# A change to a kernel

A Trainium2 kernel in raw Bass. Each change is traced through the code before it is run; then its result is given, and at the end why.

## The kernel

This version passes the check below. Parts that the changes do not touch are left out, as marked.

~~~python
from contextlib import ExitStack
import concourse.bass as bass
from concourse import mybir
F32 = mybir.dt.float32
F32R = mybir.dt.float32r
BF16 = mybir.dt.bfloat16
U32 = mybir.dt.uint32
I32 = mybir.dt.int32
ALU = mybir.AluOpType
ACT = mybir.ActivationFunctionType
AX = mybir.AxisListType
P = 128
BATCH, SEQ, DIM = 4, 1024, 128
TILES = SEQ // P
ALL = BATCH * TILES
HALF = 512
# ... lines 17 to 28 left out
TOP = 2
UNROLL = 8
HALVES = 2
FULL_NB = TOP * ALL // HALVES - (EXPERTS - 1)
# ... lines 33 to 40 stand in the diff
HEAD_COLS = DIM + 2 * EXPERTS
# ... lines 42 to 48 stand in the diff
    def __init__(self, eng, sem, base=0):
        self.eng, self.sem, self.base, self.n = eng, sem, base, 0
    def __call__(self, ins):
        self.n += 1
        ins.then_inc(self.sem, 1)
        self.eng.wait_ge(self.sem, self.base + self.n)
def row_moments(dve, link, stats, mean, spread, work, tiles, spread_twice=None):
    even, odd = stats[:, 0:tiles, 1], stats[:, 0:tiles, 4]
    link(dve.tensor_tensor(mean, even, odd, ALU.add))
    link(dve.tensor_tensor(work, even, odd, ALU.subtract))
# ... lines 59 to 75 left out
    both = k["x_dev"][:, plain.start:twice.stop]
# ... lines 77 to 79 left out
    both = slice(plain.start, twice.stop)
# ... lines 81 to 97 left out
def setup_phase(nc, d, k):
    with ExitStack() as ctx, ExitStack() as phase:
        def sb(name, shape, dt=F32):
            return ctx.enter_context(nc.sbuf_tensor(name, shape, dt))
        sems = []
        def sem(name):
            sems.append(ctx.enter_context(nc.semaphore(name)))
# ... lines 105 to 109 left out
        vec_rows = ctx.enter_context(nc.psum_tensor("vec_rows", [P, HALF], F32))
        small_turned = ctx.enter_context(nc.psum_tensor("small_turned", [P, HALF], F32))
        row_numbers = ctx.enter_context(nc.psum_tensor("row_numbers", [P, HALF], F32))
# ... lines 113 to 123 left out
        gate_ps, weight_ps = (ctx.enter_context(nc.psum_tensor(n, [P, HALF], F32)) for n in ("gate_ps", "weight_ps"))
# ... lines 125 to 129 left out
        block = phase.enter_context(nc.Block())
        @block.sync
        def _(sp):
            sp.dma_start(k["x"][:, 0:TILES * DIM].rearrange("p (n e) -> p n e", e=DIM),
                         d["x"][0].rearrange("(n p) e -> p n e", p=P)).then_inc(x_in, 16)
            for i, name in enumerate(("ln1_g", "ln1_b", "ln2_g", "ln2_b")):
                sp.dma_start(k["ln_cols"][:, i:i + 1], d[name].rearrange("(p a) -> p a", a=1)).then_inc(col_in, 16)
# ... lines 137 to 149 left out
        def _(act):
# ... lines 151 to 155 left out
            gains, biases = (k["ln_cols"][:, i:i + 1] for i in (2, 3))
# ... lines 157 to 159 left out
            act.copy(plain_w[:, 0:DIM], small_turned[:, 0:DIM])
            act.wait_ge(row_zero, 1)
            act.copy(constant_row[:, P - 1:P], k["ln_cols"][:, 1:2]).then_inc(row_done, 1)
            act.wait_ge(gates_full, 1)
            act.copy(gained_w[:, DIM + EXPERTS:], gate_ps[:, 0:EXPERTS])
            act.copy(k["gate_bias"][:, :], gate_ps[:, EXPERTS:2 * EXPERTS]).then_inc(gates_done, 1)
            act.wait_ge(folded_full, 1)
            act.copy(plain_w[:, DIM:DIM + EXPERTS], gate_ps[:, 2 * EXPERTS:3 * EXPERTS]).then_inc(folded_done, 1)
            act.wait_ge(folded_done, 1)
            act.activation(gained_w[:, 0:DIM + EXPERTS], plain_w[:, 0:DIM + EXPERTS], ACT.Identity, scale=k["ln_cols"][:, 0:1]).then_inc(gained_done, 1)
            act.wait_ge(weights_full, 1)
            act.copy(k["head_w"][:, :], weight_ps[:, 0:HEAD_COLS]).then_inc(copied, 1)
        @block.gpsimd
        def _(pool):
            pool.memset(k["ident"][:, :], 0.0).then_inc(ident_zero, 1)
            pool.memset(k["mask"][:, :], 0.0).then_inc(ident_zero, 1)
            pool.wait_ge(ident_zero, 2)
            pool.affine_select(out=k["ident"][:, :], in_=k["ident"][:, :], compare_op=ALU.not_equal, fill=1.0,
# ... lines 178 to 190 left out
            pool.tensor_tensor(centring[:, :], centring[:, :], k["ident"][:, :], ALU.add).then_inc(centring_done, 1)
            pool.affine_select(out=folding[:, :], in_=k["ident"][:, :], compare_op=ALU.not_equal, fill=-1.0,
# ... lines 193 to 200 left out
        def _(dve):
            dve.memset(ones_row[:, :], 1.0).then_inc(ones_done, 1)
            dve.wait_ge(ident_done, 1)
            dve.tensor_copy(k["ident16"][:, :], k["ident"][:, :]).then_inc(ident16_done, 1)
# ... lines 205 to 212 left out
            for t in range(TILES):
                dve.tensor_scalar(k["a_z"][:, t, :], k["x"][:, t * DIM:(t + 1) * DIM], k["a_mean"][:, t:t + 1], k["a_rstd"][:, t:t + 1],
                                  ALU.subtract, ALU.mult)
# ... lines 216 to 230 left out
            for i in range(RING):
# ... lines 232 to 234 left out
        def _(pe):
            pe.wait_ge(ident_done, 1)
            pe.wait_ge(small_in, 32)
            pe.transpose(small_turned[:, 0:DIM], small_raw[:, 0, :], k["ident"][:, :])
            pe.transpose(small_turned[:, DIM:DIM + EXPERTS], small_raw[0:EXPERTS, 1, :],
                         k["ident"][0:EXPERTS, 0:EXPERTS]).then_inc(small_full, 1)
# ... lines 241 to 260 left out
def attention_phase(nc, d, k):
# ... lines 262 to 269 left out
    with ExitStack() as ctx, ExitStack() as phase:
        def sb(name, shape, dt=F32):
            return ctx.enter_context(nc.sbuf_tensor(name, shape, dt))
        sems = []
        def sem(name):
            sems.append(ctx.enter_context(nc.semaphore(name)))
# ... lines 276 to 296 left out
        banks = [ctx.enter_context(nc.psum_tensor(f"a_bank{i}", [P, HALF], F32)) for i in range(RINGS)]
        o_acc = ctx.enter_context(nc.psum_tensor("a_o_acc", [P, SEQ], F32))
# ... lines 299 to 311 left out
        def score_units():
            def one(j, q0, q1):
                step = heads_in(q1 - q0)
# ... lines 315 to 323 left out
        def max_units():
            for qt in range(TILES):
                w = (qt + 1) * P
                for part, (k0, k1) in enumerate(((0, min(w, HALF)), (HALF, w)) if w > HALF else ((0, w),)):
                    step = heads_in(k1 - k0) if qt else 2
# ... lines 329 to 630 left out
        def _(act):
# ... lines 632 to 640 left out
            def empty_z(u, tiles):
                src = u.next()
                u.wait_full(act)
                act.copy(zT[:, tiles[0] * P:(tiles[-1] + 1) * P], src[:, 0:len(tiles) * P]).then_inc(u.free(), 1)
            def projected(u, t):
# ... lines 646 to 648 left out
                act.copy(v_next[:, t, :, :].rearrange("p h s -> p (h s)"), src[:, 2 * DIM:3 * DIM]).then_inc(u.free(), 1)
                return u.n
            def values(u, made):
                for n in made:
                    u.wait_emptied(act, n)
                act.copy(v1[:, :, :, 0:HD], v_next[:, :, :, :]).then_inc(v_ready, 1)
            def empty(u, dst):
                src = u.next()
                u.wait_full(act)
                act.copy(dst, src[:, :]).then_inc(u.free(), 1)
# ... lines 659 to 663 left out
            def empty_out(G):
                act.wait_ge(weighed, G + 1)
                act.copy(oT[:, :], o_acc[:, :]).then_inc(o_free, 1)
# ... lines 667 to 723 left out
        def _(pool):
# ... lines 725 to 736 left out
            def stack_keys(nb, g):
# ... lines 738 to 742 left out
                pool.tensor_tensor(ks[:, :, :, 2 * HD:3 * HD].bitcast(F32R), key, ks[:, :, :, 0:HD], ALU.subtract)
                pool.tensor_copy(ks[:, :, :, HD:2 * HD], ks[:, :, :, 0:HD]).then_inc(stack_ready, 1)
            def stack_queries(nb, g):
# ... lines 746 to 751 left out
                pool.tensor_tensor(qs[:, :, :, HD:2 * HD].bitcast(F32R), query, qs[:, :, :, 0:HD], ALU.subtract)
# ... lines 753 to 807 left out
        def _(dve):
# ... lines 809 to 818 left out
            def token_norm(link, nb):
                dve.wait_ge(dev_ready, 2 * nb)
                link(dve.reciprocal(rstd[:, :], dev[:, :]))
                for t in range(TILES):
                    ins = dve.tensor_scalar(z[:, t, :], x_tile(nb, t), mean[:, t:t + 1], rstd[:, t:t + 1], ALU.subtract, ALU.mult)
# ... lines 824 to 860 left out
            def stack_first(link):
# ... lines 862 to 866 left out
                dve.tensor_tensor(ks[:, :, :, 2 * HD:3 * HD].bitcast(F32R), key, ks[:, :, :, 0:HD], ALU.subtract)
                dve.tensor_tensor(qs[:, :, :, HD:2 * HD].bitcast(F32R), query, qs[:, :, :, 0:HD], ALU.subtract)
# ... lines 869 to 877 left out
            def shift(u, link, g, n, made):
# ... lines 879 to 884 left out
                dve.scalar_tensor_tensor(out=lo.bitcast(F32R), in0=maxima[:, mine, :, 0], scalar=-1.0, in1=hi,
                                         op0=ALU.mult, op1=ALU.subtract).then_inc(shift_ready, 1)
# ... lines 887 to 967 left out
            before = link.n
            for b in range(BATCH - 1):
                link, u = Link(dve, link_sem, before + b * LINKS_BATCH), Units(b, UNITS_BEFORE)
# ... lines 971 to 975 left out
            link, u = Link(dve, link_sem, before + b * LINKS_BATCH), Units(b, UNITS_BEFORE)
# ... lines 977 to 988 left out
def moe_phase(nc, d, k, name, first_time, out_dram=None, first_half=0):
# ... lines 990 to 993 left out
    CHUNKS = 3 * EXPERTS
    RAWS = 12
    FACTOR_PARTS = CH * DIM // HALF
# ... lines 997 to 1004 stand in the diff
    SUMS_FROM, BACK_AFTER, ADDS_FROM, ADDS_PAIR = 18, HALF_NB + 12, HALF_NB + 7, 3
    with ExitStack() as ctx, ExitStack() as phase:
        def sb(n, shape, dt=F32):
            return ctx.enter_context(nc.sbuf_tensor(f"{name}_{n}", shape, dt))
        sems = []
        def sem(n):
            sems.append(ctx.enter_context(nc.semaphore(f"{name}_{n}")))
            return sems[-1]
        def pair(n):
            return [ctx.enter_context(nc.psum_tensor(f"{name}_{n}{i}", [P, HALF], F32)) for i in range(2)]
# ... lines 1015 to 1030 left out
        at_block = staged[:, 0:NB * ZONES * EXPERTS].rearrange("p (n e) -> p n e", e=ZONES * EXPERTS)
        expert_sum, zone, code_of = sb("expert_sum", [P, NB]), sb("zone", [P, NB]), sb("code_of", [P, NB])
        expert_of = sb("expert_of", [1, NB], I32)
        row_of32, row_of = sb("row_of32", [P, TOP, ALL]), sb("row_of", [P, TOP, ALL], U32)
        first_at = sb("first_at", [P, ALL])
# ... lines 1036 to 1052 stand in the diff
        gate, up, out = pair("gate"), pair("up"), pair("out")
        inner_turn = out
        t_turn, y_ps = (ctx.enter_context(nc.psum_tensor(f"{name}_{n}", [P, HALF], F32)) for n in ("t_turn", "y_ps"))
        tally = [t_turn, y_ps]
        raw_in = [sem(f"raw_in{i}") for i in range(RAWS)]
# ... lines 1058 to 1069 left out
        sent, scattered = (k[n, name] for n in ("sent", "scattered"))
        if not first_time:
            sems.extend(sent)
            sems.extend(scattered)
        loaded = [sem(f"loaded{i}") for i in range(UNROLL)]
        t_turned, t32_ready, goes_ready, t_hi_ready, t_lo_ready, gate_full, up_full, inner_turned, y_full, y_ready = (
            sem(n) for n in ("t_turned", "t32_ready", "goes_ready", "t_hi_ready", "t_lo_ready", "gate_full", "up_full",
                             "inner_turned", "y_full", "y_ready"))
        silu_ready, inner_ready, innerT_ready = (
            [sem(f"{n}{i}") for i in range(2)] for n in ("silu_ready", "inner_ready", "innerT_ready"))
# ... lines 1080 to 1086 left out
        KEPT = UNITS * P // HALF
# ... lines 1088 to 1090 left out
        block = phase.enter_context(nc.Block(no_gpsimd_drain=first_time))
# ... lines 1092 to 1111 left out
        def _(sp):
# ... lines 1113 to 1117 left out
            for c in range(CHUNKS if first_time else 0):
                e, mat, _ = chunk(c)
                if c >= RAWS:
                    sp.wait_ge(weight_full, c - RAWS + 1)
                if mat == 2:
                    ins = sp.dma_start(raw[c % RAWS][:, :], d["down_proj"][e])
                else:
                    ins = sp.dma_start(raw[c % RAWS][:, :].rearrange("p (n h) -> p n h", h=DIM),
                                       d[("gate_proj", "up_proj")[mat]][e].rearrange("(n p) h -> p n h", p=P))
                ins.then_inc(raw_in[c % RAWS], 16)
            def load(n):
                sp.dma_start(t_rows[n % UNROLL][:, :], sent_rows[n * P:(n + 1) * P, :]).then_inc(loaded[n % UNROLL], 16)
            def keep_weights(piece):
                i, n = divmod(piece, KEPT)
                cols = slice(n * HALF, (n + 1) * HALF)
                sp.dma_start(k["weights"][i][:, cols].bitcast(F32), prepared[i][:, cols].bitcast(F32)).then_inc(weights_kept, 16)
            def kept_by(n):
                return KEPT * len(prepared) * (n - UNROLL) // (NB - UNROLL)
            def bring_back(a):
                sp.wait_ge(x_summed, SUM_PARTS)
                for i, s in enumerate(scattered):
                    sp.wait_ge(s, scattered_by((HALF_NB, NB)[a], i))
# ... lines 1140 to 1148 left out
            sp.wait_ge(sent[0], 16 * SENT)
            for n in range(UNROLL):
# ... lines 1151 to 1154 left out
            for n in range(UNROLL, NB):
                if n == FULL_NB:
                    sp.wait_ge(sent[1], 16 * SENT)
                sp.wait_ge(goes_ready, n - UNROLL + 1)
# ... lines 1159 to 1164 left out
            if first_time:
                sp.wait_ge(weights_kept, 16 * KEPT * len(prepared))
                for i, s in enumerate(scattered):
                    sp.wait_ge(s, scattered_by(NB, i))
# ... lines 1169 to 1182 left out
        def _(pe):
            def turn_weight(c):
                pe.wait_ge(raw_in[c % RAWS], 16 * (c // RAWS + 1))
# ... lines 1186 to 1189 left out
                for j in range(BLOCKS):
                    mm = pe.transpose(out[c % 2][:, j * P:(j + 1) * P], raw[c % RAWS][:, j * P:(j + 1) * P], k["ident"][:, :])
                mm.then_inc(weight_full, 1)
            def head(a):
                def turn_group(g):
# ... lines 1195 to 1198 left out
                    for t in range(GTOK):
                        mm = pe.transpose(gate[g % 2][:, t * P:(t + 1) * P], norm[g % 2][:, t * DIM:(t + 1) * DIM], k["ident"][:, :])
# ... lines 1201 to 1203 left out
                for i, g in enumerate(mine):
# ... lines 1205 to 1208 left out
                    for j in range(PAIRS):
                        if q:
                            pe.wait_ge(product_free, PAIRS * (q - 1) + j + 1)
                        for t in range(2):
                            at = (2 * j + t) * P
                            mm = pe.matmul(up[j][:, t * HEAD_COLS:(t + 1) * HEAD_COLS], normT[g % 2][:, at:at + P], k["head_w"][:, :],
# ... lines 1215 to 1236 left out
            if first_time:
                pe.wait_ge(factors_in, 32)
                for i in range(FACTOR_PARTS):
# ... lines 1240 to 1243 left out
                    for j in range(HALF // DIM):
                        at = i * HALF + j * DIM
                        mm = pe.transpose(out[i % 2][:, j * P:(j + 1) * P], staged[:, at:at + DIM], k["ident"][:, :])
# ... lines 1247 to 1250 left out
                pe.wait_ge(down_taken, DOWNS)
                pe.wait_ge(early_ready, 1)
            else:
                count(1)
# ... lines 1255 to 1261 stand in the diff
                pe.matmul(to[:, :], t_hi[i][:, :], w_hi[w][:, cols], start=False, stop=False)
                return pe.matmul(to[:, :], t_hi[i][:, :], w_lo[w][:, cols], start=False, stop=True)
            def turn_inner(b):
                p = b % 2
                pe.wait_ge(inner_ready[p], b // 2 + 1)
                if b >= 2:
                    pe.wait_ge(innerT_ready[p], b // 2)
                for ib in range(BLOCKS):
                    mm = pe.transpose(inner_turn[p][:, ib * P:(ib + 1) * P], inner[p][:, ib * P:(ib + 1) * P], k["ident"][:, :])
# ... lines 1271 to 1281 left out
                mm.then_inc(y_full, 1)
            def expert(b):
                if b == FULL_NB:
                    pe.wait_ge(table_ready, 1)
# ... lines 1286 to 1308 stand in the diff
                turn_inner(b)
                down(b - 1, experts.pop(b - 1))
            down(NB - 1, experts.pop(NB - 1))
        @block.scalar
        def _(act):
# ... lines 1314 to 1337 left out
            def weight_high(c):
                _, mat, cols = chunk(c)
                act.wait_ge(weight_full, c + 1)
                if mat == 2:
                    act.copy(w_down[:, cols], out[c % 2][:, :]).then_inc(down_taken, 1)
                else:
                    act.copy(w_hi[mat][:, cols], out[c % 2][:, :]).then_inc(weight_hi, 1)
            def head(a):
# ... lines 1346 to 1350 left out
                for i, g in enumerate(mine):
                    act.wait_ge(turn_full, g - GROUPS_BEFORE + 1)
                    act.activation(normT[g % 2][:, :], gate[g % 2][:, :], ACT.Identity, bias=k["ident"][:, P - 1:P],
# ... lines 1354 to 1360 left out
                if a and first_time:
                    for i in range(FACTOR_PARTS):
                        act.wait_ge(factors_turned, i + 1)
                        act.activation(k["uvT"][:, i * HALF:(i + 1) * HALF], out[i % 2][:, :], ACT.Identity, scale=MSG_SCALE).then_inc(factors_kept, 1)
# ... lines 1365 to 1375 left out
            if first_time:
                act.activation(k["uv"][:, :], staged[:, :], ACT.Identity, scale=MSG_SCALE).then_inc(factors_scaled, 1)
            keep_rows(1)
            act.wait_ge(gap_ready, 1)
# ... lines 1380 to 1399 stand in the diff
                act.activation(silu[p][:, :], gate[p][:, :], ACT.Silu).then_inc(silu_ready[p], 1)
                if b:
                    copy_turned(b - 1)
            copy_turned(NB - 1)
# ... lines 1404 to 1407 left out
        def _(pool):
# ... lines 1409 to 1412 left out
            def centre(g):
                mine = slice(g * GTOK, (g + 1) * GTOK)
                pool.tensor_tensor(by_tile(h, g), by_tile(k["x"], g), over_row(k["x_mean"][:, mine]), ALU.subtract).then_inc(y_part, 1)
# ... lines 1416 to 1421 left out
                    pool.wait_ge(y_part, g + 1)
                    pool.tensor_tensor(by_tile(h, g), by_tile(h, g), over_row(k["x_rstd"][:, plain:plain + GTOK]), ALU.mult).then_inc(y_done, 1)
            def send(a, j):
                t, n = j // TOP, j % TOP
# ... lines 1426 to 1435 stand in the diff
            else:
                plain_half()
                pool.wait_ge(places_ready, 1)
                pool.wait_ge(norm_kept, HALF_GROUPS)
                for j in range(SENT):
# ... lines 1441 to 1452 stand in the diff
                        pool.wait_ge(added, PAIRS * (GROUPS_ALL - GROUPS_BEFORE))
                    from_col = GROUPS_BEFORE * COLS + part * SUM_COLS
                    cols = slice(from_col, from_col + SUM_COLS)
                    pool.tensor_tensor(k["x"][:, cols], k["x"][:, cols], h[:, cols], ALU.add).then_inc(x_summed, 1)
        @block.vector
        def _(dve):
# ... lines 1459 to 1469 left out
            def weight_low(c):
                e, mat, cols = chunk(c)
                dve.wait_ge(weight_hi, c - DOWNS + 1)
                dve.tensor_tensor(w_lo[mat][:, cols], out[c % 2][:, :], w_hi[mat][:, cols].bitcast(F32), ALU.subtract).then_inc(weight_free, 1)
            def head(a):
                for i, g in enumerate(groups(a)):
# ... lines 1476 to 1479 left out
                    for j in range(PAIRS):
# ... lines 1481 to 1483 left out
                        product = up[j][:, 0:2 * HEAD_COLS].rearrange("p (t e) -> p t e", e=HEAD_COLS)
# ... lines 1485 to 1531 left out
            def choose(a):
# ... lines 1533 to 1536 left out
                pick_first(others, values, second[:, mine], first_at[:, mine])
# ... lines 1538 to 1558 left out
            def blocks_of(a, counts):
# ... lines 1560 to 1565 left out
                link(dve.tensor_tensor(place[:, :, :], counts[:, :, :], tile_counts, ALU.subtract))
# ... lines 1567 to 1581 left out
            def placed(a, upto):
                fulls = parts[:, 0, :]
                if a:
                    dve.tensor_tensor(place[:, :, :], place[:, :, :], over_tiles(open_rows[:, :]), ALU.add)
                    link(dve.scalar_tensor_tensor(out=firsts[:, 2, :], in0=upto, scalar=half_blocks[:, 0:1], in1=fulls, op0=ALU.add, op1=ALU.subtract))
                    dve.tensor_scalar(beyond[:, :, :], place[:, :, :], float(P), None, ALU.is_ge)
                    link(dve.scalar_tensor_tensor(out=jump[:, :], in0=firsts[:, 2, :], scalar=-1.0, in1=firsts[:, 1, :], op0=ALU.add, op1=ALU.subtract))
                else:
                    flat_parts = parts[:, :, :].rearrange("p n e -> p (n e)")
                    link(dve.tensor_tensor(firsts[:, 0:2, :].rearrange("p n e -> p (n e)"), upto, flat_parts, ALU.subtract))
                    dve.scalar_tensor_tensor(out=beyond[:, :, :], in0=over_tiles(fulls), scalar=float(P), in1=place[:, :, :], op0=ALU.mult, op1=ALU.is_le)
                    link(dve.tensor_tensor(jump[:, :], firsts[:, 1, :], upto[:, 0:EXPERTS], ALU.subtract))
# ... lines 1594 to 1609 left out
            def early_table():
                bounds = [P, FULL_NB, EXPERTS]
                link(dve.tensor_copy(k["numbers"][:, :], tally[0][:, 2 * FLAT:2 * FLAT + NB]))
                numbers = k["numbers"][:, 0:FULL_NB].unsqueeze(2).broadcast_to(bounds)
                link(dve.tensor_tensor(at_block[:, 0:FULL_NB, 0:EXPERTS], numbers, firsts[:, 0, :].unsqueeze(1).broadcast_to(bounds), ALU.is_ge))
                link(dve.tensor_reduce(expert_sum[:, 0:FULL_NB], at_block[:, 0:FULL_NB, 0:EXPERTS], AX.X, ALU.add))
                dve.tensor_scalar(k["early_code"][:, :], expert_sum[:, 0:FULL_NB], -1.0, float(EXPERTS + 1), ALU.mult, ALU.add)
                dve.tensor_scalar(k["early_expert"][:, :], expert_sum[0:1, 0:FULL_NB], -1.0, None, ALU.add).then_inc(early_ready, 1)
            def table_sums():
                made = slice(FULL_NB, NB)
                bounds = [P, NB - made.start, ZONES * EXPERTS]
# ... lines 1621 to 1626 left out
            def table_codes():
                made = slice(FULL_NB, NB)
# ... lines 1629 to 1653 left out
                carry(upto)
                early_table()
            late_scales()
            head(1)
# ... lines 1658 to 1679 stand in the diff
                if n:
                    dve.wait_ge(first_added, t + 1)
                g, t_in = divmod(at, GTOK)
                dve.scalar_tensor_tensor(out=xs, in0=landing(a, g)[:, ds((TOP * t_in + n) * DIM, DIM)], scalar=(share, ratio)[n][:, ds(t, 1)],
# ... lines 1684 to 1687 left out
            def add_beside(n):
# ... lines 1689 to 1694 left out
                    add_choice(0, t + 1, t + 1, 0)
                else:
                    add_choice(0, t + place_in - 1, t + place_in - 1, 1)
                    if first_time and t + place_in >= 2:
# ... lines 1699 to 1709 stand in the diff
                    dve.wait_ge(inner_turned, b - 1)
                dve.tensor_tensor(inner[p][:, :], silu[p][:, :], up[p][:, :], ALU.mult).then_inc(inner_ready[p], 1)
                if b >= 2:
                    result(b - 2)
# ... lines 1714 to 1726 left out
            for b in (NB - 2, NB - 1):
# ... lines 1728 to 1743 left out
def message_phase(nc, k):
# ... lines 1745 to 1760 left out
    COUNT_AT, SENT_FROM, SENDS_EACH = 2, 4, 3
    with ExitStack() as ctx, ExitStack() as phase:
        def sb(n, shape, dt=F32):
            return ctx.enter_context(nc.sbuf_tensor(f"m_{n}", shape, dt))
        sems = []
        def sem(n):
            sems.append(ctx.enter_context(nc.semaphore(f"m_{n}")))
            return sems[-1]
        def ps(n, width):
            return ctx.enter_context(nc.psum_tensor(f"m_{n}", [P, width], F32))
# ... lines 1771 to 1782 left out
        v1T_hi, v1T_lo, v2T_hi, v2T_lo = (sb(n, [P, HALF], F32R) for n in ("v1T_hi", "v1T_lo", "v2T_hi", "v2T_lo"))
# ... lines 1784 to 1789 left out
        head_norm, head_normT = flat_z[:, 0:HALF], flat_z[:, HALF:2 * HALF]
# ... lines 1791 to 1796 left out
        at_block = flat_z[:, 3 * ROUTE:3 * ROUTE + FULL_NB * EXPERTS].rearrange("p (n e) -> p n e", e=EXPERTS)
        expert_sum = flat_z[:, 5 * ROUTE:5 * ROUTE + FULL_NB]
# ... lines 1799 to 1807 left out
        best, second, open_rows, half_blocks, firsts = (k[n] for n in ("best", "second", "open_rows", "half_blocks", "firsts"))
        f_ps = [ps(f"f_ps{s}", SEQ) for s in range(2)]
        v2_ps, v1_ps = ps("v2_ps", HALF), ps("v1_ps", HALF)
        unit = [ps(f"unit{i}", HALF) for i in range(2)]
# ... lines 1812 to 1830 left out
        scattered = k["scattered", "f1"]
        sems.extend(scattered)
# ... lines 1833 to 1837 left out
        block = phase.enter_context(nc.Block())
# ... lines 1839 to 1872 left out
        def _(sp):
            for to, of in ((slice(0, RANK), slice(RANK, P)), (slice(RANK, P), slice(0, RANK))):
                sp.dma_start(swapped_uv[to, :], k["uv"][of, :]).then_inc(factors_swapped, 16)
            def swap(m, p):
# ... lines 1877 to 1879 left out
                sp.dma_start(dst[RANK:P, HALF:SEQ].bitcast(F32), src[0:RANK, HALF:SEQ].bitcast(F32)).then_inc(swapped[p], 16)
# ... lines 1881 to 1895 left out
            for i, s in enumerate(scattered):
                sp.wait_ge(s, scattered_by(NB, i))
# ... lines 1898 to 1916 left out
        def _(pe):
            def turn_z(b):
                for i in range(2):
# ... lines 1920 to 1922 left out
                    for t in range(4):
                        mm = pe.transpose(unit[i][:, t * P:(t + 1) * P], z[:, 4 * i + t, :], k["ident"][:, :])
                    mm.then_inc(z_full, 1)
            def factors(m, p, b, c):
# ... lines 1927 to 1929 left out
                for i in range(2):
                    if not (isinstance(m, int) and m < 3):
                        pe.wait_ge(msg_added, 2 * (m - 3) + i + 1)
                    cols = slice(i * HALF, (i + 1) * HALF)
# ... lines 1934 to 1936 left out
            def head_turn(m, i):
                pe.wait_ge(uv_taken, 2 * m + 1)
                pe.wait_ge(head_normed, i + 1)
                for j in range(STEPS[i][1] - STEPS[i][0]):
                    mm = pe.transpose(unit[0][:, j * P:(j + 1) * P], head_norm[:, j * DIM:(j + 1) * DIM], k["ident"][:, :])
# ... lines 1942 to 1955 left out
            def by_token(m):
                pe.wait_ge(uv_taken, 2 * m + 2)
                for t in range(TILES):
                    for a in range(2):
                        rows = slice(a * RANK, (a + 1) * RANK)
                        to, part = unit[a][:, t * RANK:(t + 1) * RANK], tile_of(uv32[rows, :], t)
                        if t:
                            mm = pe.transpose(to, part, k["ident"][rows, rows])
# ... lines 1964 to 2086 left out
        def _(act):
# ... lines 2088 to 2091 left out
            def high_z(b):
                for i in range(2):
                    act.wait_ge(z_full, 2 * b + i + 1)
                    act.copy(permuted(zT_hi[:, :], i), natural(unit[i][:, :])).then_inc(zT_high, 1)
            def empty_factors(m, p):
                if not first(m):
                    act.wait_ge(lo_ready, m)
                for i in range(2):
# ... lines 2100 to 2102 left out
                    act.copy(own_hi[p][:, cols], unit[i][:, :]).then_inc(uv_taken, 1)
            def empty_tokens(m, p):
                for i in range(2):
                    act.wait_ge(tok_full, 2 * m + i + 1)
                    act.copy(tok[p][:, i, :, :].rearrange("p t r -> p (t r)"), unit[i][:, :]).then_inc(tok_taken, 1)
            def swap_high(m, p):
                act.wait_ge(uv_taken, 2 * m + 2)
                act.copy(swap_hi[p][0:RANK, :], uv32[RANK:P, :])
                act.copy(swap_hi[p][RANK:P, HALF:SEQ], uv32[0:RANK, HALF:SEQ]).then_inc(high_swapped, 1)
# ... lines 2112 to 2118 left out
            def high_targets(n):
# ... lines 2120 to 2122 left out
                act.copy(v2T_hi[:, :], v2_ps[:, :]).then_inc(v2_high, 1)
            def high_sources(n, g):
                act.wait_ge(p1_done, 2 * n + g + 1)
                cols = slice(g * 2 * P, (g + 1) * 2 * P)
                act.copy(v1T_hi[:, cols], v1_ps[:, cols]).then_inc(v1_high, 1)
# ... lines 2128 to 2195 left out
        def _(pool):
            def low_factors(m, p):
                pool.wait_ge(uv_taken, 2 * m + 2)
                pool.tensor_tensor(own_lo[p][:, :], uv32[:, :], own_hi[p][:, :].bitcast(F32), ALU.subtract).then_inc(lo_ready, 1)
# ... lines 2200 to 2216 left out
            def plain_rows(g):
# ... lines 2218 to 2220 left out
                pool.tensor_tensor(own, xs, over_row(k["x_mean"][:, mine]), ALU.subtract).then_inc(plain_part, 1)
# ... lines 2222 to 2227 left out
            def send(j):
                t, choice = divmod(j, TOP)
                pool.wait_ge(places_ready, 1)
                pool.wait_ge(rows_kept, t // 2 + 1)
                pool.indirect_dma_start(k["sent_rows", "f2"][:, :], bass.IndirectOffsetOnAxis(ap=k["early_rows"][:, choice, t:t + 1], axis=0),
                                        rows0[:, t, :], None).then_inc(k["sent", "f2"][0], 16)
# ... lines 2234 to 2250 left out
        def _(dve):
# ... lines 2252 to 2276 left out
            def normalise(b):
# ... lines 2278 to 2282 left out
                for t in range(TILES):
                    n = b * TILES + t
                    ins = dve.tensor_scalar(z[:, t, :], k["x"][:, n * DIM:(n + 1) * DIM], means[:, n:n + 1], rstds[:, n:n + 1],
                                            ALU.subtract, ALU.mult)
                    if t % 4 == 3:
                        ins.then_inc(z_ready, 1)
            def low_z(b):
                for i in range(2):
                    dve.wait_ge(zT_high, 2 * b + i + 1)
                    dve.tensor_tensor(permuted(zT_lo[:, :], i), natural(unit[i][:, :]), permuted(zT_hi[:, :].bitcast(F32), i),
                                      ALU.subtract).then_inc(zT_ready, 1)
            def weights(m, c, p):
# ... lines 2295 to 2299 left out
                dve.tensor_tensor(w_lo[p][:, :], src, w_hi[p][:, :].bitcast(F32), ALU.subtract).then_inc(w_ready, 1)
            def turn(n, j, s):
# ... lines 2302 to 2306 left out
            def empty_targets(n):
                dve.wait_ge(v2_high, n + 1)
                dve.tensor_tensor(v2T_lo[:, :], v2_ps[:, :], v2T_hi[:, :].bitcast(F32), ALU.subtract).then_inc(v2_taken, 1)
            def empty_sources(n, g):
                dve.wait_ge(v1_high, 2 * n + g + 1)
                cols = slice(g * 2 * P, (g + 1) * 2 * P)
                dve.tensor_tensor(v1T_lo[:, cols], v1_ps[:, cols], v1T_hi[:, cols].bitcast(F32), ALU.subtract).then_inc(v1_taken, 1)
# ... lines 2314 to 2324 left out
            def add_to_x(b):
                for i in range(2):
                    dve.wait_ge(msg_full, 2 * b + i + 1)
                    x4 = k["x"][:, b * TILES * DIM + i * HALF:b * TILES * DIM + (i + 1) * HALF]
# ... lines 2329 to 2377 left out
            def route_second():
                pick_first(other, second[:, 0:EARLY], first_at[:, :])
# ... lines 2380 to 2393 left out
            def route_blocks(upto_tile):
                rows_of = upto_tile[:, EARLY - 1, :]
                dve.tensor_copy(blocks_int[:, :], rows_of)
                link(dve.tensor_tensor(place, upto_tile, tile_counts, ALU.subtract))
# ... lines 2398 to 2403 left out
            def route_firsts():
# ... lines 2405 to 2412 left out
                link(dve.tensor_tensor(firsts[:, 0:2, :].rearrange("p n e -> p (n e)"), upto, flat_parts, ALU.subtract))
# ... lines 2414 to 2416 left out
                link(dve.tensor_tensor(jump[:, :], firsts[:, 1, :], upto[:, 0:EXPERTS], ALU.subtract))
# ... lines 2418 to 2429 left out
            def early_table():
                bounds = [P, FULL_NB, EXPERTS]
                numbers = k["numbers"][:, 0:FULL_NB].unsqueeze(2).broadcast_to(bounds)
# ... lines 2433 to 2440 left out
            def body(b, c, n, p):
                taken = taken_step(b, c)
                turn(n, 0, 0)
                if not first(n):
                    empty_targets(n - 1)
                turn(n, 0, 1)
# ... lines 2447 to 2459 left out
                for s in range(2):
                    turn(n, 1, s)
# ... lines 2462 to 2465 left out
                for s in range(2):
                    turn(n, 2, s)
# ... lines 2468 to 2500 left out
                for s in range(2):
                    turn(n, 3, s)
# ... lines 2503 to 2518 left out
def hybrid_kernel(nc, d, out):
    def allocate(ctx, k, shapes):
        for name, (shape, dt) in shapes.items():
            k[name] = ctx.enter_context(nc.sbuf_tensor(name, shape, dt))
    k = {"back_rows": nc.dram_tensor("back_rows", (DUMP + RING * TOP * P, DIM), F32, kind="Internal").ap()}
    k["weights"] = [nc.dram_tensor(f"weights_{n}", (P, UNITS * P), F32 if n == "down" else F32R, kind="Internal").ap()
                    for n in ("gate_hi", "up_hi", "gate_lo", "up_lo", "down")]
    for name in ("f1", "f2"):
        k["sent_rows", name] = nc.dram_tensor(f"{name}_sent_rows", (NB * P, ROW), F32, kind="Internal").ap()
# ... lines 2528 to 2534 stand in the diff
                            "head_w": ([P, HEAD_COLS], F32), "gate_bias": ([P, EXPERTS], F32),
                            "x_mean": ([P, ALL], F32), "x_away": ([P, ALL], F32), "x_work": ([P, ALL // HALVES], F32),
                            "x_dev": ([P, 2 * ALL], F32), "x_rstd": ([P, 2 * ALL], F32),
                            "below": ([P, P], F32), "ones": ([P, P], F32), "sent_to": ([P, ALL], F32)})
        with ExitStack() as attention:
            allocate(attention, k, {"ident16": ([P, P], BF16), "mask": ([P, P], BF16),
                                    "w_qkv": ([P, 3 * DIM], F32), "w_o": ([P, DIM], F32),
                                    "ln_rows": ([P, 4 * HD], F32), "bo_rows": ([P, DIM], F32),
                                    "clear_rows": ([P, RING, ROW], F32),
# ... lines 2544 to 2551 left out
        allocate(whole, k, {"uv": ([P, CH * DIM], F32), "uvT": ([P, CH * P], F32),
                            "ratio": ([P, ALL], F32), "share": ([P, ALL], F32),
                            "best": ([P, ALL], F32), "second": ([P, ALL], F32),
                            "open_rows": ([P, EXPERTS], F32), "half_blocks": ([P, 1], F32),
                            "firsts": ([P, ZONES, EXPERTS], F32), "numbers": ([P, NB], F32),
                            "early_code": ([P, FULL_NB], F32), "early_expert": ([1, FULL_NB], I32),
# ... lines 2558 to 2583 left out
~~~

## The check

Each version is built for the chip and then run in the instruction-level simulator with its race detector on. The run must end, and the outputs must be finite and agree with the reference within bounds. A version can fail by a data race, a semaphore race, a deadlock, NaN or inf, wrong values, a read of memory that it has not written, or a refusal by the build. The simulator fills memory that was never written with NaN and refuses most reads of bytes that still belong to an earlier tile. The race detector takes semaphore waits and drains, with what follows from them, as order. Queue order serves between TensorE's matmuls and transposes, except in the row-tile case below; on another engine it does not order a compute instruction's write after an earlier compute instruction's read, whatever the distance. It also counts as data races, when nothing orders them, two engines on one PSUM bank and 32-partition quadrant, reads included; two matmuls from different row tiles of one tiling mode into one bank and quadrant; and two Pool instructions in which different Q7 cores both read or both write the same 16 partitions, the cores being counted from each operand's start partition. A wait on an engine's compute instruction covers its earlier compute instructions. Most reads of SBUF or PSUM bytes last written under another tensor's name are refused, padding included.

## Change 1, to the kernel above

~~~diff
--- before.py
+++ after.py
@@ -33,8 +33,9 @@
 HALF_NB = TOP * ALL // HALVES + EXPERTS - 1
 NB = TOP * ALL + EXPERTS - 1
 RING = 4
-RESULTS = 10
-GOES = 16
+SCATTERS = 10
+RESULTS = 26
+GOES = 32
 ROW = DIM + 2
 DUMP = TOP * ALL * P
 CLEARED = range(0, NB, RING)
@@ -42,7 +43,7 @@
 ZONES = 3
 EARLY_SENDS = 32
 def scattered_by(blocks, i):
-    return 16 * len(range(i, blocks, RESULTS))
+    return 16 * len(range(i, blocks, SCATTERS))
 def ds(start, size):
     return bass.DynSlice(start, size)
 class Link:
@@ -997,8 +998,9 @@
     HALF_TILES = ALL // HALVES
     FLAT = HALF_TILES * EXPERTS
     SENT = TOP * HALF_TILES
-    LEAD, SENDS_EACH = 8, 2
+    SEND_FROM, SCATTER_FROM, EACH = 4, 20, 2
     PAIRS = GTOK // 2
+    AHEAD, TURNS = 2, 3
     GROUPS_BEFORE = first_half * HALF_GROUPS
     SUM_COLS = ALL * DIM // (2 * GROUPS_ALL)
     SUM_PARTS = 2 * (GROUPS_ALL - GROUPS_BEFORE)
@@ -1036,17 +1038,19 @@
         best, second = k["best"], k["second"]
         ratio, share = k["ratio"], k["share"]
         raw = [k[n][:, i * HALF:(i + 1) * HALF] for n in ("uv", "uvT") for i in range(FACTOR_PARTS)]
-        raw += [sb(f"raw{i}", [P, HALF])[:, :] for i in range(RAWS - len(raw))]
+        own_raw = [sb(f"raw{i}", [P, HALF])[:, :] for i in range(RAWS - len(raw))]
+        raw += own_raw
         w_hi, w_lo = ([sb(f"w_{part}{i}", [P, UNITS * P], F32R) for i in range(2)] for part in ("hi", "lo"))
         w_down = sb("w_down", [P, UNITS * DIM])
         t_rows = [sb(f"t_rows{i}", [P, ROW]) for i in range(UNROLL)]
         goes_to = [sb(f"goes_to{i}", [P, 1], U32) for i in range(GOES)]
-        t32 = [sb(f"t32{i}", [P, P]) for i in range(2)]
-        t_hi, t_lo = ([sb(f"{n}{i}", [P, P], F32R) for i in range(2)] for n in ("t_hi", "t_lo"))
+        t32 = [sb(f"t32{i}", [P, P]) for i in range(TURNS)]
+        t_hi, t_lo = ([sb(f"{n}{i}", [P, P], F32R) for i in range(TURNS)] for n in ("t_hi", "t_lo"))
         silu = [sb(f"silu{i}", [P, HALF]) for i in range(2)]
         inner = [sb(f"inner{i}", [P, HALF]) for i in range(2)]
         innerT = [sb(f"innerT{i}", [P, HALF]) for i in range(2)]
-        y_rows = [sb(f"y_rows{i}", [P, DIM]) for i in range(RESULTS)]
+        y_rows = [r[:, i * DIM:(i + 1) * DIM] for r in own_raw for i in range(HALF // DIM)]
+        y_rows += [sb(f"y_rows{i}", [P, DIM])[:, :] for i in range(RESULTS - len(y_rows))]
         sent_rows, back_rows = k["sent_rows", name], k["back_rows"]
         flat_rows = [r[:, :, :].rearrange("p t e -> p (t e)") for r in rows]
         norm, normT = inner, silu
@@ -1255,7 +1259,9 @@
                 pe.wait_ge(weights_in, 16 * PIECES * len(prepared))
             def turn_rows(b):
                 pe.wait_ge(loaded[b % UNROLL], 16 * (b // UNROLL + 1))
-                pe.transpose(t_turn[:, 0:P], t_rows[b % UNROLL][:, 0:DIM], k["ident"][:, :]).then_inc(t_turned, 1)
+                if b >= 2:
+                    pe.wait_ge(t32_ready, b - 1)
+                pe.transpose(t_turn[:, (b % 2) * P:(b % 2 + 1) * P], t_rows[b % UNROLL][:, 0:DIM], k["ident"][:, :]).then_inc(t_turned, 1)
             def products(to, w, e, i):
                 cols = ds(e * INTER, INTER)
                 pe.matmul(to[:, :], t_lo[i][:, :], w_hi[w][:, cols], start=True, stop=False)
@@ -1286,23 +1292,23 @@
                 src = k["early_expert"] if b < FULL_NB else expert_of
                 return pe.value_load(src[0:1, b:b + 1], min_val=0, max_val=EXPERTS - 1)
             experts = {0: expert(0)}
-            turn_rows(0)
+            for b in range(AHEAD):
+                turn_rows(b)
             for b in range(NB):
                 p, e = b % 2, experts[b]
                 if b >= 2:
                     turn_inner(b - 2)
                 if b >= 3:
                     down(b - 3, experts.pop(b - 3))
-                if b + 1 < NB:
-                    pe.wait_ge(t32_ready, b + 1)
-                    turn_rows(b + 1)
+                if b + AHEAD < NB:
+                    turn_rows(b + AHEAD)
                 pe.wait_ge(t_lo_ready, b + 1)
                 if b >= 2:
                     pe.wait_ge(silu_ready[p], b // 2)
-                products(gate[p], 0, e, p).then_inc(gate_full, 1)
+                products(gate[p], 0, e, b % TURNS).then_inc(gate_full, 1)
                 if b >= 2:
                     pe.wait_ge(inner_ready[p], b // 2)
-                products(up[p], 1, e, p).then_inc(up_full, 1)
+                products(up[p], 1, e, b % TURNS).then_inc(up_full, 1)
                 if b + 1 < NB:
                     experts[b + 1] = expert(b + 1)
             for b in (NB - 2, NB - 1):
@@ -1380,20 +1386,21 @@
             act.activation(ratio[:, :], second[:, :], ACT.Exp).then_inc(ratio_ready, 1)
             def high_rows(b):
                 act.wait_ge(t32_ready, b + 1)
-                if b >= 2:
-                    act.wait_ge(up_full, b - 1)
-                act.copy(t_hi[b % 2][:, :], t32[b % 2][:, :]).then_inc(t_hi_ready, 1)
+                if b >= TURNS:
+                    act.wait_ge(up_full, b - TURNS + 1)
+                act.copy(t_hi[b % TURNS][:, :], t32[b % TURNS][:, :]).then_inc(t_hi_ready, 1)
             def copy_turned(b):
                 p = b % 2
                 act.wait_ge(inner_turned, b + 1)
                 if b >= 2:
                     act.wait_ge(y_full, b - 1)
                 act.copy(innerT[p][:, :], inner_turn[p][:, :]).then_inc(innerT_ready[p], 1)
-            high_rows(0)
+            for b in range(AHEAD):
+                high_rows(b)
             for b in range(NB):
                 p = b % 2
-                if b + 1 < NB:
-                    high_rows(b + 1)
+                if b + AHEAD < NB:
+                    high_rows(b + AHEAD)
                 act.wait_ge(gate_full, b + 1)
                 if b >= 2:
                     act.wait_ge(inner_ready[p], b // 2)
@@ -1426,10 +1433,21 @@
                 to = k["early_rows"][:, n, t:t + 1] if first_half and not a else row_of[:, n, a * HALF_TILES + t:a * HALF_TILES + t + 1]
                 pool.indirect_dma_start(sent_rows[:, :], bass.IndirectOffsetOnAxis(ap=to, axis=0),
                                         rows[a][:, t, :], None).then_inc(sent[a], 16)
+            def paced(step, second):
+                if second:
+                    pool.wait_ge(inner_ready[step % 2], step // 2 + 1)
+                else:
+                    pool.wait_ge(goes_ready, min(step + AHEAD + 1, NB))
             def scatter(n):
                 pool.wait_ge(y_ready, n + 1)
+                if SCATTER_FROM + n // EACH > n + 1:
+                    paced(SCATTER_FROM + n // EACH, n % EACH)
+                if n >= SCATTERS:
+                    pool.wait_ge(scattered[n % SCATTERS], 16 * (n // SCATTERS))
+                if n >= FULL_NB + RING:
+                    pool.wait_ge(scattered[(n - RING) % SCATTERS], 16 * ((n - RING) // SCATTERS + 1))
                 pool.indirect_dma_start(back_rows[:, :], bass.IndirectOffsetOnAxis(ap=goes_to[n % GOES][:, :], axis=0),
-                                        y_rows[n % RESULTS][:, :], None).then_inc(scattered[n % RESULTS], 16)
+                                        y_rows[n % RESULTS][:, :], None).then_inc(scattered[n % SCATTERS], 16)
             if first_half:
                 for j in range(EARLY_SENDS, SENT):
                     send(0, j)
@@ -1441,12 +1459,11 @@
                     send(0, j)
             pool.wait_ge(places_ready, HALVES - first_half)
             pool.wait_ge(norm_kept, GROUPS_ALL - GROUPS_BEFORE)
-            for j in range(LEAD):
+            for j in range(SENT):
+                paced(SEND_FROM + j // EACH, j % EACH)
                 send(1, j)
             for n in range(NB):
                 scatter(n)
-                for j in range(LEAD + SENDS_EACH * n, min(LEAD + SENDS_EACH * (n + 1), SENT)):
-                    send(1, j)
                 part = n - SUMS_FROM
                 if 0 <= part < SUM_PARTS:
                     if not part:
@@ -1658,22 +1675,22 @@
             choose(1)
             dve.tensor_tensor(second[:, :], second[:, :], best[:, :], ALU.subtract).then_inc(gap_ready, 1)
             def rows_in(b):
-                p, slot = b % 2, b % UNROLL
+                turn, slot = b % TURNS, b % UNROLL
                 dve.wait_ge(t_turned, b + 1)
-                if b >= 2:
-                    dve.wait_ge(t_lo_ready, b - 1)
-                dve.tensor_scalar(t32[p][:, :], t_turn[:, 0:P], k["ln_cols"][:, 2:3], k["ln_cols"][:, 3:4],
+                if b >= TURNS:
+                    dve.wait_ge(t_lo_ready, b - TURNS + 1)
+                dve.tensor_scalar(t32[turn][:, :], t_turn[:, (b % 2) * P:(b % 2 + 1) * P], k["ln_cols"][:, 2:3], k["ln_cols"][:, 3:4],
                                   ALU.mult, ALU.add).then_inc(t32_ready, 1)
                 codes = k["early_code"] if b < FULL_NB else code_of
                 dve.scalar_tensor_tensor(out=goes_to[b % GOES][:, :], in0=t_rows[slot][:, DIM + 1:DIM + 2], scalar=codes[:, b:b + 1],
                                          in1=t_rows[slot][:, DIM:DIM + 1], op0=ALU.not_equal, op1=ALU.add).then_inc(goes_ready, 1)
                 dve.wait_ge(t_hi_ready, b + 1)
-                dve.tensor_tensor(t_lo[p][:, :], t32[p][:, :], t_hi[p][:, :].bitcast(F32), ALU.subtract).then_inc(t_lo_ready, 1)
+                dve.tensor_tensor(t_lo[turn][:, :], t32[turn][:, :], t_hi[turn][:, :].bitcast(F32), ALU.subtract).then_inc(t_lo_ready, 1)
             def result(b):
                 dve.wait_ge(y_full, b + 1)
-                before = b - (RESULTS if b < FULL_NB else RING)
+                before = b - RESULTS
                 if before >= 0:
-                    dve.wait_ge(scattered[before % RESULTS], 16 * (before // RESULTS + 1))
+                    dve.wait_ge(scattered[before % SCATTERS], 16 * (before // SCATTERS + 1))
                 dve.tensor_copy(y_rows[b % RESULTS][:, :], y_ps[:, 0:DIM]).then_inc(y_ready, 1)
             def add_choice(a, at, t, n):
                 xs = k["x"][:, ds(t * DIM, DIM)]
@@ -1699,11 +1716,12 @@
                         token_stats(t + place_in - 2)
             take_counts(1)
             counts = scan(1)
-            rows_in(0)
+            for b in range(AHEAD):
+                rows_in(b)
             for b in range(NB):
                 p = b % 2
-                if b + 1 < NB:
-                    rows_in(b + 1)
+                if b + AHEAD < NB:
+                    rows_in(b + AHEAD)
                 dve.wait_ge(silu_ready[p], b // 2 + 1)
                 dve.wait_ge(up_full, b + 1)
                 if b >= 2:
@@ -2528,7 +2546,7 @@
     with ExitStack() as whole:
         for name in ("f1", "f2"):
             k["sent", name] = [whole.enter_context(nc.semaphore(f"{name}_sent{i}")) for i in range(HALVES)]
-            k["scattered", name] = [whole.enter_context(nc.semaphore(f"{name}_scattered{i}")) for i in range(RESULTS)]
+            k["scattered", name] = [whole.enter_context(nc.semaphore(f"{name}_scattered{i}")) for i in range(SCATTERS)]
         allocate(whole, k, {"x": ([P, ALL * DIM], F32),
                             "stats": ([P, ALL, 6], F32),
                             "ident": ([P, P], F32), "ln_cols": ([P, 4], F32),
~~~

### Trace

1. The hunks, in order.
 - Constants: `SCATTERS = 10` is new. `RESULTS` goes from 10 to 26 and `GOES` from 16 to 32. `scattered_by` now strides by `SCATTERS`.
 - `moe_phase` constants: `LEAD, SENDS_EACH` become `SEND_FROM, SCATTER_FROM, EACH = 4, 20, 2`; `AHEAD, TURNS = 2, 3` are new.
 - Buffers: `own_raw` is named. `t32`, `t_hi` and `t_lo` become three slots. `y_rows` becomes column slices of `own_raw` plus extra tensors.
 - PE: `turn_rows` alternates between two 128-column parts of `t_turn`, with a wait on `t32_ready`. Two blocks are turned before the loop. `products` takes slot `b % TURNS`.
 - ACT: `high_rows` uses three slots and runs two ahead.
 - Pool: `paced` is new, and `scatter` gains waits. All second-half sends come before the scatters.
 - DVE: `rows_in` uses three slots and the alternating part, two ahead. `result` waits on the scatter 26 earlier.
 - Allocation: the `scattered` semaphores number `SCATTERS`.

2. Constants and semaphores. ALL is 32, so SENT = 2*16 = 32, FULL_NB = 33 - EXPERTS, and NB = 63 + EXPERTS. EXPERTS is not printed; 8 serves as an illustration, giving FULL_NB 25, HALF_NB 39 and NB 71. Ten `scattered` semaphores are indexed by `n % SCATTERS` in every printed increment and wait, and `scattered_by` counts the same residues.
 Could two scatters in flight fill one semaphore together? Scatter 10 first waits for `scattered[0]` at 16*(10//10) = 16, which is scatter 0 complete, and scatter 20 waits for 32. The line `pool.wait_ge(scattered[n % SCATTERS], 16 * (n // SCATTERS))` keeps one DMA in flight per semaphore.

3. `y_rows` over `own_raw`. The slices keep the tensor name `raw{i}`, so writer and reader share a name. The earlier users are the weight DMAs and PE's `turn_weight` transposes. PE's `pe.wait_ge(down_taken, DOWNS)` stands before its expert work, and `result(0)` follows `y_full`, whose matmuls come later on the same PE queue than those transposes. The reuse is ordered. The split between `own_raw` and extra tensors depends on the unprinted CH, so no space total can be formed.

4. `y_rows` and `goes_to` reuse. `result(26)` waits for scatter 0: `scattered[0]` at 16. `result(36)` waits for scatter 10: 32. The 26-slot ring is protected.
 `goes_to[0]` is rewritten by `rows_in(32)`, in DVE iteration 30. Iteration 28 ran `result(26)`, which waited for scatter 0. For block 40, iteration 36 ran `result(34)`, which waited for scatter 8. The 32-slot ring holds too.

5. Can `paced` deadlock? Send 0 takes step 4, `goes_ready` at 7. Send 31 takes step 19 with second = 1, so `inner_ready[1]` at 10, which is block 19. SP waits for `sent[1]` only at n = FULL_NB (25 in the illustration), so blocks 0 to 24 load without it, and the sends need at most block 21's `goes_ready` (22, from send 30). Scatter 0 needs `goes_ready` at 23, block 22, also loaded.
 DVE first needs a scatter in iteration 28, `result(26)`. For m up to 35, scatter m asks for pace step 20 + m//2, while DVE iteration 28 + m is what waits on it, so the pace step comes earlier. Scatter 37 has 20 + 18 > 38 false, so pacing has stopped. No cycle appears in the printed lines.

6. The three-slot chain. ACT's `high_rows(3)` waits for `up_full` at 1, so PE has finished with `t_hi[0]` and, through queue order, `t_lo[0]`. DVE's `rows_in(3)` waits for `t_lo_ready` at 1 before rewriting `t32[0]`; DVE's own subtraction read it last, and ACT's read is covered because that subtraction waited for `t_hi_ready` at 1. Writing `t_lo[0]` waits for `t_hi_ready` at 4, which follows ACT's wait for `up_full` at 1. The SBUF slots are ordered.

7. `t_turn`. It is a tensor of shape `[P, HALF]` in F32, so 512*4 = 2048 bytes per partition: exactly one bank, all four quadrants. Even blocks write columns 0 to 127 and odd blocks columns 128 to 255. These are disjoint columns of one bank. The question is whether PE's write of one part is ordered against DVE's read of the other.

 First trip. PE runs `for b in range(AHEAD): turn_rows(b)`. `turn_rows(0)` waits for `loaded[0]` at 16, transposes into columns 0 to 127 and raises `t_turned` to 1. `turn_rows(1)` waits only for `loaded[1]` at 16, since `if b >= 2:` skips the `t32_ready` wait, and writes columns 128 to 255. DVE's `rows_in(0)` waits for `t_turned` at 1 and then reads `t_turn[:, 0:P]` in the `tensor_scalar` into `t32[0]`.
 Does anything put that read before or after transpose 1? DVE's wait covers transpose 0 only. PE waits for nothing from `rows_in(0)` between its two transposes. `loaded[1]` comes from an SP DMA in the initial `for n in range(UNROLL)` group; the body of that loop is partly left out, but no printed line makes it follow `rows_in(0)`. The two accesses are unordered.

8. The steady state. In PE iteration 0, `turn_rows(2)` waits for `t32_ready` at 1: the read of block 0 is done, the read of block 1 need not be. Transpose 2 can therefore write the bank while `rows_in(1)` reads columns 128 to 255. In iteration 10, `turn_rows(12)` waits for 11, covering blocks 0 to 10, while block 11's read may be under way. The last, `turn_rows(NB - 1)`, has the same gap of one block. The wait protects the columns being overwritten and not the bank.
 The removed `pe.wait_ge(t32_ready, b + 1)` before `turn_rows(b + 1)` was the line that made PE wait for the previous block's read.

9. Is sharing a bank between disjoint columns harmful? The Trainium skill's PSUM page says that a TensorE write and a VectorE read in one bank and quadrant collide even at disjoint columns, and that guarding must be by bank and quadrant rather than by address. The check counts exactly this as a data race.

10. Weighing. The scatter semaphores, the rings, the pacing and the three-slot SBUF buffers close. The bank conflict is met first between transpose 1 and `rows_in(0)`, and again at nearly every block. It arises from absent ordering rather than from a rare schedule. The forecast is a data race on the `t_turn` bank, PE write against DVE read.

Verdict before the run: it fails with a data race (chance of passing: 3 in 100).

### Result

The version failed with a data race.

~~~text
PsumBankConflict: PSUM bank conflict (core 0): DVE READ(f1_t_turn) and the earlier PE WRITE(f1_t_turn) both use PSUM bank 6, partitions 0-31, and nothing orders them: the earlier instruction is PE instruction #3505 and engine DVE is only synchronized with PE instructions through #3504.
Prior Instruction I-10210 :  PE Matmult wait:S[f1_loaded1]>=16 out=[dt.float32@f1_t_turn_set+128:[[512, 128], [1, 128]]] in=[dt.float32@ident_set:[[128, 128], [1, 128]], dt.float32@f1_t_rows1_set:[[130, 128], [1, 128]]] start_tensor_calc=True stop_tensor_calc=True is_transpose=True tile_size=(128, 128) tile_position=(0, 0)  update:S[f1_t_turned]++1
Current Instruction I-16659 : DVE TensorScalarPtr wait:S[f1_t_turned]>=1 out=[dt.float32@f1_t320_set:[[128, 128], [1, 128]]] in=[dt.float32@f1_t_turn_set:[[512, 128], [1, 128]], dt.float32@ln_cols_set+2:[[4, 128], [1, 1]], dt.float32@ln_cols_set+3:[[4, 128], [1, 1]]] op0=AluOpType.mult reverse0=False op1=AluOpType.add reverse1=False apply_transpose=False is_tensor_scalar_addr=False is_scalar_tensor_tensor=False is_tensor_tensor_scan=False negate_second_output=False  update:S[f1_t32_ready]++1
~~~

## Trying a fix

Steps 7 and 8 found this: PE #3505 is transpose 1, waiting on `f1_loaded1`; DVE, synchronized through #3504, is `rows_in(0)`; bank 6 is `t_turn`. Each transpose needs the preceding block's read finished. Eight PSUM tensors fill all banks, so waiting is preferable to another bank.

~~~diff
--- before.py
+++ after.py
@@ -1260,6 +1260,6 @@
             def turn_rows(b):
                 pe.wait_ge(loaded[b % UNROLL], 16 * (b // UNROLL + 1))
-                if b >= 2:
-                    pe.wait_ge(t32_ready, b - 1)
+                if b:
+                    pe.wait_ge(t32_ready, b)
                 pe.transpose(t_turn[:, (b % 2) * P:(b % 2 + 1) * P], t_rows[b % UNROLL][:, 0:DIM], k["ident"][:, :]).then_inc(t_turned, 1)
             def products(to, w, e, i):
~~~

Transpose b now follows the read by `rows_in(b - 1)`, and `t_turned` orders the read of block b after it, so the bank is never shared at once. The new risk is deadlock: in PE iteration b the wait needs `rows_in(b + 1)`, which DVE issues in iteration b - 1 after work that PE has already released. The count closes. Left-out lines, and faults hidden in the later scatters, remain the larger risk. Chance of passing: 83 in 100.

The patched version passed the check.

The run confirms that waiting for the previous block's read removes the conflict and that neither a deadlock nor a second fault shows in the check; the patched version was not run on a chip. It is a cure: each added wait is order the bank needs. It gives up the overlap of a transpose with that read, so the alternating columns of `t_turn` no longer serve a purpose. Blocks are still turned two ahead. The pacing and rings passed only together with the rest.

## Why change 1 failed

The deciding rule is in the check's text and on the Trainium skill's PSUM page: two engines on one bank and quadrant conflict even at disjoint columns. Before the change, PE waited for each block's read ahead of the next transpose. That page measured a TensorE write against a VectorE read on trn2 raising `PSUM_COLLISION`, with wrong read data, so an overlap can give wrong values on a chip; this kernel was not run on one.

The trace in hindsight. The forecast was right, and steps 7 to 9 decided it: the unguarded second transpose, the one-block lag of `t32_ready`, and the bank rule.

In step 5 the range "m up to 35" leaves out scatter 36, which is still paced, since 38 > 37. The same comparison covers it: step 38 comes before DVE iteration 64.

Step 3 left the space total open because CH is not printed, and EXPERTS = 8 was only illustrative. The patched version keeps the rings, pacing and three slots, and its pass settles them for this check.

To carry over. When a PSUM bank is split by columns so that one engine can run ahead of another, check that every two accesses from different engines to one bank and quadrant, reads included, are ordered one way or the other, in the prologue too. Order between accesses to the same columns is not enough.
